# A transformer layer with causal attention, a shared expert and routed experts

A Trainium2 kernel in raw Bass, and a series of changes to it. Each change is traced through the code, then its result is given.

The kernel normalises 2,048 token rows, projects them to queries, keys, values and gate logits, applies rotary factors, and runs causal attention over 16 batch-and-group units with the row maximum subtracted before `Exp`. `route` picks two of 16 experts per token and builds one-hot matrices whose matmuls give the gather indices and weights of 47 tiles; a shared expert and the output projection write `out`, and the expert tiles are then added to it by indirect DMA. Each engine has a `Lane` that records operations, and each recorded operation carries the tokens (semaphore and count) it waits for. `order` interleaves generator chains by estimated time, `free` holds the tokens that release each of the eight PSUM banks, and `issue` emits every lane in its recorded order. SBUF tiles are stacked; the bytes of `rope` and `inner` are used again by later tiles once their `ExitStack` is closed.

## The inputs

The reference program's inputs, by name, type and shape:

~~~text
L0_attn_x: float32 [4, 512, 256]
L0_attn_Wq: float32 [256, 256]
L0_attn_Wk: float32 [64, 256]
L0_attn_Wv: float32 [64, 256]
L0_attn_Wp: float32 [256, 256]
L0_ffn_gate_w: float32 [16, 256]
L0_ffn_w_gate_up: float32 [16, 256, 352]
L0_ffn_w_down: float32 [16, 176, 256]
L0_ffn_shared_gate_up: float32 [256, 704]
L0_ffn_shared_down: float32 [352, 256]
~~~

## The kernel

This version passes the check below.

~~~python
from contextlib import ExitStack
import numpy as np
import concourse.bass as bass
from concourse import mybir
F32 = mybir.dt.float32
F32R = mybir.dt.float32r
BF16 = mybir.dt.bfloat16
I32 = mybir.dt.int32
U32 = mybir.dt.uint32
ALU = mybir.AluOpType
ACT = mybir.ActivationFunctionType
AX = mybir.AxisListType.X
P = 128
NB, T, D = 4, 512, 256
NT = NB * T // P
NE, NI, NS = 16, 176, 352
HI = NI // 2
NTILE = 2 * NB * T // P + NE - 1
CW = 256 + 64 + 64 + NE
NEG = -3.0e38
EPS = 1e-5
SH = (128, 128, 96)
WHEN = {}
def ready(*after):
    t = 0
    for tok in after:
        if isinstance(tok, list):
            t = max(t, ready(*tok))
        else:
            t = max(t, WHEN[tok[0].name, tok[1]])
    return t
class Lane:
    def __init__(self, sem):
        self.sem, self.n, self.ops, self.t = sem, 0, [], 0
    def do(self, fn, *after, ns=100):
        self.n += 1
        self.ops.append((after, fn, self.sem, 1))
        self.t = max(self.t, ready(*after)) + ns
        WHEN[self.sem.name, self.n] = self.t + 230
        return (self.sem, self.n)
    def dma(self, fn, count, *after, ns=60, lat=2300):
        count.n += 16
        self.ops.append((after, fn, count.sem, 16))
        self.t = max(self.t, ready(*after)) + ns
        WHEN[count.sem.name, count.n] = self.t + lat
        return (count.sem, count.n)
    def wait(self, *after):
        self.ops.append((after, None, None, 0))
    def issue(self, eng):
        reached = {}
        for after, fn, sem, inc in self.ops:
            for tok in after:
                for s, v in tok if isinstance(tok, list) else [tok]:
                    if reached.get(s.name, 0) < v:
                        eng.wait_ge(s, v)
                        reached[s.name] = v
            if fn is not None:
                fn(eng).then_inc(sem, inc)
class Count:
    def __init__(self, sem):
        self.sem, self.n = sem, 0
def build(nc, a):
    WHEN.clear()
    with ExitStack() as ctx:
        def sb(name, shape, dt, where=ctx):
            return where.enter_context(nc.sbuf_tensor("t_" + name, shape, dt))
        def sem(name):
            return ctx.enter_context(nc.semaphore("s_" + name))
        def counts(name, n):
            return [Count(sem(f"{name}{i}")) for i in range(n)]
        pe, dve, act, pool, sp = (Lane(sem(n)) for n in ("pe", "dve", "act", "pool", "sp"))
        xn_d = nc.dram_tensor("xn_d", (NB * T, D), F32).ap()
        ps = ctx.enter_context(nc.psum_tensor("ps", [P, 8, 512], F32))
        free = [[] for _ in range(8)]
        wcat = sb("wcat", [P, 2, CW], F32)
        wp = sb("wp", [P, 2, D], F32)
        wsg = sb("wsg", [P, 2, 2 * NS], F32)
        wsd = sb("wsd", [P, 3, D], F32)
        idf = sb("idf", [P, P], F32)
        idb = sb("idb", [P, P], BF16)
        idr = sb("idr", [P, P], F32R)
        cmask = sb("cmask", [P, P], BF16)
        tri = sb("tri", [P, P], BF16)
        oneb = sb("oneb", [P, P], BF16)
        cosv = sb("cosv", [P, 4, 16], F32)
        sinv = sb("sinv", [P, 4, 16], F32)
        iota = sb("iota", [P, P], F32)
        iof = sb("iof", [P, 64], F32)
        tri16 = sb("tri16", [P, NE, NE], F32)
        pcol = sb("pcol", [P, 1], F32)
        pcol2 = sb("pcol2", [P, 1], F32)
        xnT = sb("xnT", [P, 2, NB * T], F32)
        vaug = sb("vaug", [P, NT, 4, 32], F32)
        att = sb("att", [P, NT, D], F32)
        stt = sb("stt", [P, NT, 6], F32)
        mv = sb("mv", [P, NT, 2], F32)
        ve = sb("ve", [P, NT], F32)
        sd = sb("sd", [P, NT], F32)
        r0 = sb("r0", [P, NT], F32)
        r1 = sb("r1", [P, NT], F32)
        rs = sb("rs", [P, NT], F32)
        lg = sb("lg", [P, NT, NE], F32)
        m8 = sb("m8", [P, NT, 8], F32)
        i8 = sb("i8", [P, NT, 8], U32)
        ef = sb("ef", [P, 2, NT], F32)
        zz = sb("zz", [P, NT], F32)
        rz = sb("rz", [P, NT], F32)
        e2 = sb("e2", [P, NT], F32)
        ne = sb("ne", [P, NE], F32)
        nt = sb("nt", [P, NE], F32)
        off = sb("off", [P, NE], F32)
        cend = sb("cend", [P, NE], F32)
        phf = sb("phf", [P, 2 * NT], F32)
        plf = sb("plf", [P, 2 * NT], F32)
        tokv = sb("tokv", [P, 2 * NT], F32)
        wv = sb("wv", [P, 2, NT], F32)
        gw = sb("gw", [P, 2 * NTILE], F32)
        gidx = sb("gidx", [P, NTILE], U32)
        sidx = sb("sidx", [P, NTILE], U32)
        es = sb("es", [1, NTILE], F32)
        eo = sb("eo", [1, 2, NTILE], I32)
        oT = sb("oT", [P, 2, 512], F32)
        rd = sb("rd", [P, 2, 4, 4], F32)
        mhl = sb("mhl", [P, 2, 4, 8], F32R)
        nm = sb("nm", [P, 2, 4, 4], F32)
        mT = sb("mT", [8, 2, 512], F32)
        rope = ExitStack()
        t1 = sb("t1", [P, 2, 20, 16], F32, rope)
        t2 = sb("t2", [P, 2, 20, 16], F32, rope)
        rq = sb("rq", [P, 2, 20, 16], F32, rope)
        rope.close()
        A1 = sb("A1", [P, 2, NT, NE], F32)
        Ab = sb("Ab", [P, NT, NE], BF16)
        lz = sb("lz", [P, NT, NE], F32)
        pe_ = sb("pe_", [P, NT, NE], F32)
        pq = sb("pq", [P, 2, NT, NE], F32)
        gt = sb("gt", [P, NE, NE], F32)
        ec = sb("ec", [1, NTILE, NE], F32)
        ohp = sb("ohp", [P, 2, P], F32)
        oht = sb("oht", [P, 2, 2 * NTILE], F32)
        ph = sb("ph", [P, 2 * NT], U32)
        pl = sb("pl", [P, 2 * NT], U32)
        posu = sb("posu", [P, 2 * NT], U32)
        posf = sb("posf", [P, 2, NT], F32)
        sg = sb("sg", [P, 2, NS], F32)
        hh = sb("hh", [P, 2, NS], F32)
        hT = sb("hT", [P, 2, 3, P], F32)
        xr = sb("xr", [P, 2, D], F32)
        aT = sb("aT", [P, 2, 2, P], F32)
        fo = sb("fo", [P, 2, D], F32)
        inner = ExitStack()
        qst = sb("qst", [P, 8, 16, 64], F32R, inner)
        kst = sb("kst", [P, 8, 4, 64], F32R, inner)
        xb = sb("xb", [P, 2, 4, D], F32, inner)
        xn = sb("xn", [P, 4, D], F32, inner)
        sq = sb("sq", [P, 3, P], F32, inner)
        QS = sb("QS", [P, 3, 4, 512], F32R, inner)
        KS = sb("KS", [P, 3, 512], F32R, inner)
        PT = sb("PT", [P, 3, 4, 512], F32, inner)
        inner.close()
        wgu = sb("wgu", [P, NE, 2, 2 * NI], F32)
        wdn = sb("wdn", [HI, NE, 2, D], F32)
        XG = 4
        xg = sb("xg", [P, XG, D], F32)
        xgT = sb("xgT", [P, 2, 2, P], F32)
        YR = 3
        yo = sb("yo", [P, YR, D], F32)
        c_x = counts("x", 4)
        c_w = Count(sem("w"))
        c_k = Count(sem("k"))
        c_l = Count(sem("l"))
        c_z = Count(sem("z"))
        c_s = Count(sem("s"))
        x_v = a["x"].rearrange("(b i p) d -> b p i d", i=4, p=P)
        ld_x = [None] * 4
        def load_x(b, *after):
            ld_x[b] = sp.dma(lambda e: e.dma_start(xb[:, b % 2, :, :], x_v[b]), c_x[b], *after)
        load_x(0)
        w_ok = sp.dma(lambda e: e.dma_start(wcat[:], a["wcat"].rearrange("(k p) n -> p k n", p=P)), c_w)
        id_ok = sp.dma(lambda e: e.dma_start(idf[:], a["idf"]), c_l)
        load_x(1)
        for t, n in ((cosv, "cosv"), (sinv, "sinv"), (sq, "sq"), (iof, "iof"), (tri16, "tri16"), (pcol, "pcol"), (pcol2, "pcol2")):
            k_ok = sp.dma(lambda e, t=t, n=n: e.dma_start(t[:], a[n]), c_k)
        sp.dma(lambda e: e.dma_start(wp[:], a["wpT"].rearrange("(k p) n -> p k n", p=P)), c_s)
        sp.dma(lambda e: e.dma_start(wsg[:], a["wsg"].rearrange("(k p) n -> p k n", p=P)), c_s)
        sp.dma(lambda e: e.dma_start(wsd[:, 0:2, :], a["wsd"][0:256, :].rearrange("(k p) n -> p k n", p=P)), c_s)
        s_ok = sp.dma(lambda e: e.dma_start(wsd[0:96, 2, :], a["wsd"][256:NS, :]), c_s)
        dve.do(lambda e: e.tensor_copy(idb[:], idf[:]), id_ok)
        idr_ok = dve.do(lambda e: e.tensor_copy(idr[:], idf[:]), id_ok)
        for n, t in enumerate((cmask, tri, iota)):
            sq_ok = dve.do(lambda e, n=n, t=t: e.tensor_copy(t[:], sq[:, n, :]), k_ok)
        v_one = pool.do(lambda e: e.memset(vaug[:, :, :, 16:32], 1.0))
        b_one = pool.do(lambda e: e.memset(oneb[:], 1.0))
        k_one = [dve.do(lambda e, s=s: e.memset(KS[64:66, s, :].bitcast(F32), 1.0)) for s in range(3)]
        ring = [0, 1, 4, 5, 7]
        def take(bank=None):
            return bank if bank is not None else min(ring, key=lambda k: ready(free[k]))
        def at(after, bank=None):
            return lambda: max(ready(*after), ready(free[bank]) if bank is not None else
                               min(ready(free[k]) for k in ring))
        def blocked(cond, then):
            return lambda: None if cond() else then()
        def order(chains, until):
            live = [[g, next(g, "end")] for g in chains]
            need = [c for c, u in zip(live, until) if u]
            while any(c[1] != "end" for c in need):
                best = None
                for c in live:
                    t = None if c[1] == "end" else c[1]()
                    if t is not None:
                        t = max(t, pe.t + 80)
                        if best is None or t < best[0]:
                            best = (t, c)
                best[1][1] = next(best[1][0], "end")
        c_xn = counts("xn", NB)
        xn_ok = [None] * NT
        xn_wr = [None] * NB
        xT_ok = [None] * NT
        xn_read = [None] * NB
        q_read = [None] * 16
        k_read = [None] * 16
        rot_free = [None, None]
        qk_ok = [None] * NT
        v_ok = [None] * NT
        lg_ok = [None] * NT
        rq_free = [[], []]
        n_ok = [None] * NB
        def stats(b):
            s = slice(4 * b, 4 * b + 4)
            for j in range(4):
                st = dve.do(lambda e, j=j: e.bn_stats(out=stt[:, 4 * b + j, :], in_=xb[:, b % 2, j, :]), ld_x[b])
            for j in range(4):
                ag = dve.do(lambda e, j=j: e.bn_aggr(out=mv[:, 4 * b + j, :], in_=stt[:, 4 * b + j, :]), st)
            v = dve.do(lambda e: e.tensor_scalar(ve[:, s], mv[:, s, 1], EPS, None, ALU.add), ag)
            q = act.do(lambda e: e.activation(sd[:, s], ve[:, s], ACT.Sqrt), v)
            c = dve.do(lambda e: e.reciprocal(r0[:, s], sd[:, s]), q)
            c = dve.do(lambda e: e.tensor_tensor(r1[:, s], r0[:, s], r0[:, s], ALU.mult), c)
            c = dve.do(lambda e: e.tensor_tensor(r1[:, s], r1[:, s], ve[:, s], ALU.mult), c)
            c = dve.do(lambda e: e.tensor_scalar(r1[:, s], r1[:, s], -0.5, 1.5, ALU.mult, ALU.add), c)
            n_ok[b] = dve.do(lambda e: e.tensor_tensor(rs[:, s], r1[:, s], r0[:, s], ALU.mult), c)
        def norm(b):
            prior = [xn_wr[b - 1], xn_read[b - 1]] if b >= 1 else []
            for j in range(4):
                i = 4 * b + j
                xn_ok[i] = dve.do(lambda e, j=j, i=i: e.tensor_scalar(
                    xn[:, j, :], xb[:, b % 2, j, :], mv[:, i, 0:1], rs[:, i:i + 1], ALU.subtract, ALU.mult),
                    n_ok[b], *prior, ns=323)
            xn_wr[b] = sp.dma(lambda e: e.dma_start(
                xn_d.rearrange("(b i p) d -> b p i d", i=4, p=P)[b], xn[:]), c_xn[b], xn_ok[4 * b + 3])
        def turn(pair, bank):
            b, j = pair // 2, 2 * (pair % 2)
            for n in range(4):
                last = pe.do(lambda e, n=n: e.transpose(
                    ps[:, bank, n * P:(n + 1) * P],
                    xn[:, j + n % 2, (n // 2) * P:(n // 2 + 1) * P], idf[:]),
                    id_ok, xn_ok[2 * pair + 1], free[bank], ns=107)
            xn_read[b] = last
            c0 = 2 * pair * P
            ok = act.do(lambda e: e.copy(xnT[:, :, c0:c0 + 2 * P],
                                         ps[:, bank, :].rearrange("p (k t) -> p k t", k=2)), last, ns=478)
            free[bank] = [ok]
            xT_ok[2 * pair] = xT_ok[2 * pair + 1] = ok
        def project(i, bank):
            for k in range(2):
                mm = pe.do(lambda e, k=k: e.matmul(ps[:, bank, 0:CW], xnT[:, k, i * P:(i + 1) * P], wcat[:, k, :],
                                                   start=k == 0, stop=k == 1), w_ok, xT_ok[i], free[bank], ns=667)
            qk = ps[:, bank, 0:320].rearrange("p (h d) -> p h d", d=16)
            s, z = i % 2, i % 8
            cs = cosv[:, i % 4, :].unsqueeze(1).broadcast_to([P, 20, 16])
            dve.do(lambda e: e.tensor_tensor(t1[:, s], qk, cs, ALU.mult), mm, k_ok, ns=402)
            for o in range(2):
                sn = sinv[:, i % 4, 8 * o:8 * o + 8].unsqueeze(1).broadcast_to([P, 20, 8])
                d = dve.do(lambda e, o=o, sn=sn: e.tensor_tensor(
                    t2[:, s, :, 8 * o:8 * o + 8], qk[:, :, 8 - 8 * o:16 - 8 * o], sn, ALU.mult), mm, ns=235)
            v_ok[i] = act.do(lambda e: e.copy(
                vaug[:, i, :, 0:16], ps[:, bank, 320:384].rearrange("p (h d) -> p h d", d=16)), d)
            lg_ok[i] = act.do(lambda e: e.copy(lg[:, i, :], ps[:, bank, 384:CW]), d)
            free[bank] = [d, lg_ok[i]]
            old = [q_read[4 * (i // 4 - 2) + 3], k_read[4 * (i // 4 - 2) + 3]] if i >= 8 else []
            c = dve.do(lambda e: e.tensor_tensor(rq[:, s], t1[:, s], t2[:, s], ALU.add), d, rq_free[s], ns=402)
            qq = qst[:, z].rearrange("p h (r d) -> p h r d", d=16)
            q2 = rq[:, s, 0:16, :].unsqueeze(2).broadcast_to([P, 16, 2, 16])
            h1 = act.do(lambda e: e.copy(qq[:, :, 0:4:2, :], q2), c, *old, ns=520)
            kk = kst[:, z].rearrange("p h (r d) -> p h r d", d=16)
            h2 = act.do(lambda e: e.copy(
                kk[:, :, 0:4:3, :], rq[:, s, 16:20, :].unsqueeze(2).broadcast_to([P, 4, 2, 16])), c, *old, ns=200)
            pool.do(lambda e: e.tensor_tensor(qq[:, :, 1:4:2, :], q2, qq[:, :, 0:4:2, :].bitcast(F32),
                                              ALU.subtract), h1, ns=1225)
            qk_ok[i] = pool.do(lambda e: e.tensor_tensor(
                kk[:, :, 1:3, :], rq[:, s, 16:20, :].unsqueeze(2).broadcast_to([P, 4, 2, 16]),
                kk[:, :, 0:1, :].bitcast(F32).broadcast_to([P, 4, 2, 16]), ALU.subtract), h2, ns=417)
            rq_free[s] = [qk_ok[i]]
        def batch(b, banks):
            if b >= 1:
                yield blocked(lambda: xn_read[b - 1] is None or n_ok[b] is None, lambda: dve.t)
                norm(b)
            for p in range(2):
                bank = banks[p] if banks else None
                yield at([xn_ok[4 * b + 2 * p + 1]], bank)
                turn(2 * b + p, take(bank))
            for j in range(4):
                bank = banks[2 + j] if banks else None
                if b >= 2:
                    yield blocked(lambda: k_read[4 * (b - 2) + 3] is None, lambda: 0)
                yield at([xT_ok[4 * b + j]], bank)
                project(4 * b + j, take(bank))
        c_m = counts("m", 3)
        c_mt = [None] * 16
        st_read = [None] * 16
        pt_free = [[], [], []]
        npt = [0]
        o_ok = [None] * 16
        att_ok = [None] * 16
        mT_free = [[], []]
        dups, nm_ok = {}, {}
        def turn_qk(u):
            b, g, r = u // 4, u % 4, u % 3
            yield blocked(lambda: qk_ok[4 * b + 3] is None or (u >= 3 and st_read[u - 3] is None), lambda: 0)
            prior = [st_read[u - 3]] if u >= 3 else []
            got = []
            for hp in range(2):
                yield at([qk_ok[4 * b + 3]])
                bk = take()
                for tb in range(4):
                    z = (4 * b + tb) % 8
                    h = 4 * g + 2 * hp
                    src = qst[:, z, h:h + 2, :].rearrange("p h r -> p (h r)")
                    last = pe.do(lambda e, src=src, tb=tb, bk=bk: e.transpose(
                        ps[:, bk, tb * P:(tb + 1) * P].bitcast(F32R), src, idr[:]),
                        qk_ok[4 * b + tb], idr_ok, free[bk], ns=55)
                if hp == 1:
                    q_read[u] = last
                c1 = act.do(lambda e, hp=hp, bk=bk: e.copy(QS[0:64, r, 2 * hp, :], ps[0:64, bk, :]),
                            last, *prior, ns=478)
                c2 = dve.do(lambda e, hp=hp, bk=bk: e.tensor_copy(QS[0:64, r, 2 * hp + 1, :], ps[64:128, bk, :]),
                            last, *prior, ns=598)
                free[bk] = [c1, c2]
                got += [c1, c2]
            yield at([qk_ok[4 * b + 3]])
            bk = take()
            for tb in range(4):
                z = (4 * b + tb) % 8
                last = pe.do(lambda e, tb=tb, z=z, bk=bk: e.transpose(
                    ps[0:64, bk, tb * P:(tb + 1) * P].bitcast(F32R), kst[:, z, g, :], idr[:]), free[bk], ns=55)
            k_read[u] = last
            c1 = act.do(lambda e, bk=bk: e.copy(KS[0:64, r, :], ps[0:64, bk, :]), last, *prior, ns=478)
            free[bk] = [c1]
            dups[u] = got + [c1]
        def scores(u):
            r, w = u % 3, u % 2
            yield blocked(lambda: u not in dups or (u >= 2 and c_mt[u - 2] is None), lambda: 0)
            for tb in range(4):
                n = (tb + 1) * P
                per = 4 // (tb + 1) if tb < 2 else 1
                for h0 in range(0, 4, per):
                    yield at(dups[u])
                    bank = take()
                    view = ps[:, bank, 0:per * n].rearrange("p (j n) -> p j n", n=n)
                    mk = cmask[:].unsqueeze(1).broadcast_to([P, per, P])
                    pe.do(lambda e, view=view, mk=mk, n=n: e.matmul(
                        view[:, :, n - P:n], idb[:], mk, start=True, stop=True, skip_group_check=True),
                        sq_ok, free[bank], ns=per * 55)
                    for j in range(per):
                        mm = pe.do(lambda e, j=j, h0=h0, tb=tb, n=n, bank=bank: e.matmul(
                            ps[:, bank, j * n:(j + 1) * n], QS[0:64, r, h0 + j, tb * P:(tb + 1) * P], KS[0:64, r, 0:n],
                            start=False, stop=True, skip_group_check=True), dups[u], ns=n / 2.4)
                    d = dve.do(lambda e, view=view, tb=tb, h0=h0, per=per: e.tensor_reduce(
                        out=nm[:, w, tb, h0:h0 + per], in_=view, axis=AX, op=ALU.max, negate=True), mm,
                        ns=60 + per * n)
                    free[bank] = [d]
            mr = mhl[:, w]
            c = dve.do(lambda e: e.tensor_copy(mr[:, :, 0:4], nm[:, w]), d)
            c = dve.do(lambda e: e.tensor_tensor(mr[:, :, 4:8], nm[:, w], mr[:, :, 0:4].bitcast(F32), ALU.subtract), c)
            nm_ok[u] = c
        def shift(u):
            r, w = u % 3, u % 2
            yield blocked(lambda: u not in nm_ok, lambda: 0)
            c = nm_ok[u]
            yield at([c])
            bk = take()
            for tb in range(4):
                last = pe.do(lambda e, tb=tb, bk=bk: e.transpose(
                    ps[0:8, bk, tb * P:(tb + 1) * P].bitcast(F32R), mhl[:, w, tb, :], idr[:]), c, free[bk], ns=55)
            c = dve.do(lambda e, bk=bk: e.tensor_copy(mT[:, w, :], ps[0:8, bk, :]), last, mT_free[w], ns=598)
            free[bk] = [c]
            for half in range(2):
                c_mt[u] = sp.dma(lambda e, half=half: e.dma_start(
                    QS[64 + half:65 + half, r, :, :].bitcast(F32),
                    mT[4 * half:4 * half + 4, w, :]), c_m[r], c)
            mT_free[w] = [c_mt[u]]
        sel, chunk = {}, {}
        nw = [0]
        def attend(u):
            r = u % 3
            yield blocked(lambda: c_mt[u] is None, lambda: 0)
            for sb_ in range(4):
                n = 512 - sb_ * P
                chunk[u, sb_] = cs = npt[0] % 3
                yield blocked(lambda: nw[0] < npt[0] - 2, lambda: 0)
                npt[0] += 1
                nh = (1, 1, 2, 4)[sb_]
                for h0 in range(0, 4, nh):
                    yield at([c_mt[u]])
                    bk = take()
                    for j in range(nh):
                        mm = pe.do(lambda e, j=j, bk=bk, n=n, sb_=sb_, h0=h0: e.matmul(
                            ps[:, bk, j * n:(j + 1) * n], KS[0:66, r, sb_ * P:(sb_ + 1) * P],
                            QS[0:66, r, h0 + j, sb_ * P:512], start=True, stop=True),
                            free[bk], c_mt[u], k_one[r], ns=n / 2.4)
                    ex = act.do(lambda e, bk=bk, cs=cs, h0=h0, nh=nh, n=n: e.activation(
                        PT[:, cs, h0:h0 + nh, 0:n], ps[:, bk, 0:nh * n].rearrange("p (h n) -> p h n", n=n),
                        ACT.Exp, scale=0.25), mm, pt_free[cs], ns=60 + nh * n * 0.83)
                    free[bk] = [ex]
                sel[u, sb_] = pool.do(lambda e, cs=cs: e.affine_select(
                    out=PT[:, cs, :, 0:P], in_=PT[:, cs, :, 0:P], pattern=[[0, 4], [1, P]],
                    compare_op=ALU.is_ge, fill=0.0, base=0, channel_multiplier=-1), ex, ns=594)
            st_read[u] = mm
        def weigh(u):
            b, g = u // 4, u % 4
            yield blocked(lambda: u >= 2 and att_ok[u - 2] is None, lambda: 0)
            for sb_ in range(4):
                yield blocked(lambda: (u, sb_) not in sel, lambda: 0)
                yield at([sel[u, sb_]], 6)
                n0 = sb_ * P
                cs = chunk[u, sb_]
                for h in range(4):
                    mm = pe.do(lambda e, h=h, n0=n0, cs=cs, sb_=sb_: e.matmul(
                        ps[32 * h:32 * h + 32, 6, n0:512], vaug[:, 4 * b + sb_, g, :], PT[:, cs, h, 0:512 - n0],
                        start=sb_ == 0, stop=sb_ == 3), sel[u, sb_], v_one, v_ok[4 * b + sb_], free[6],
                        ns=(512 - n0) * 5 / 3 / 4 + 20)
                pt_free[cs] = [mm]
                nw[0] += 1
            o_ok[u] = act.do(lambda e: e.copy(oT[:, u % 2, :], ps[:, 6, :]), mm, ns=478)
            free[6] = [o_ok[u]]
        def settle(u):
            b, g, w = u // 4, u % 4, u % 2
            yield blocked(lambda: o_ok[u] is None, lambda: 0)
            yield at([o_ok[u]])
            bk = take()
            for tb in range(4):
                last = pe.do(lambda e, tb=tb: e.transpose(
                    ps[:, bk, tb * P:(tb + 1) * P], oT[:, w, tb * P:(tb + 1) * P], idf[:]), o_ok[u], free[bk], ns=107)
            v = ps[:, bk, :].rearrange("p (t h d) -> p t h d", h=4, d=32)
            c = dve.do(lambda e: e.reciprocal(rd[:, w], v[:, :, :, 16]), last, ns=165)
            c = dve.do(lambda e: e.tensor_tensor(
                att[:, 4 * b:4 * b + 4, 64 * g:64 * g + 64].rearrange("p t (h d) -> p t h d", d=16),
                v[:, :, :, 0:16], rd[:, w].unsqueeze(3).broadcast_to([P, 4, 4, 16]), ALU.mult), c, ns=335)
            free[bk] = [c]
            att_ok[u] = c
        g_ok = []
        p_ok = []
        e_ok = []
        def route():
            yield blocked(lambda: qk_ok[NT - 1] is None, lambda: dve.t)
            dve.wait(qk_ok[NT - 1], qk_ok[NT - 2])
            for i in range(NT):
                c = dve.do(lambda e, i=i: e.max(out=m8[:, i, :], in_=lg[:, i, :]), lg_ok[i])
            for i in range(NT):
                c = dve.do(lambda e, i=i: e.max_index(out=i8[:, i, :], in_max=m8[:, i, :], in_values=lg[:, i, :]), c)
            yield lambda: dve.t
            c1 = dve.do(lambda e: e.tensor_copy(ef[:, 0, :], i8[:, :, 0]), c)
            c1 = dve.do(lambda e: e.tensor_copy(ef[:, 1, :], i8[:, :, 1]), c)
            io16 = iof[:, 0:NE].unsqueeze(1).broadcast_to([P, NT, NE])
            for s in range(2):
                c = dve.do(lambda e, s=s: e.tensor_tensor(
                    A1[:, s], io16, ef[:, s, :].unsqueeze(2).broadcast_to([P, NT, NE]), ALU.is_equal), c1, k_ok)
            ab = dve.do(lambda e: e.tensor_tensor(Ab[:], A1[:, 0], A1[:, 1], ALU.add), c)
            yield lambda: dve.t
            c = dve.do(lambda e: e.tensor_tensor(
                lz[:], lg[:], m8[:, :, 0:1].broadcast_to([P, NT, NE]), ALU.subtract), c1)
            c3 = dve.do(lambda e: e.tensor_tensor(e2[:], m8[:, :, 1], m8[:, :, 0], ALU.subtract), c)
            x1 = act.do(lambda e: e.activation(lz[:], lz[:], ACT.Exp), c3)
            x2 = act.do(lambda e: e.activation(e2[:], e2[:], ACT.Exp), c3)
            c = dve.do(lambda e: e.tensor_reduce(out=zz[:], in_=lz[:], axis=AX, op=ALU.add), x1)
            c = dve.do(lambda e: e.reciprocal(rz[:], zz[:]), c)
            dve.do(lambda e: e.tensor_copy(wv[:, 0, :], rz[:]), c)
            w_ok2 = dve.do(lambda e: e.tensor_tensor(wv[:, 1, :], e2[:], rz[:], ALU.mult), c, x2)
            yield at([ab])
            rb = take()
            cb = min((k for k in ring if k != rb), key=lambda k: ready(free[k]))
            pe.do(lambda e: e.matmul(ps[:, rb, 0:256], tri[:], Ab[:].rearrange("p i e -> p (i e)"),
                                     start=True, stop=True, skip_group_check=True), ab, sq_ok, free[rb])
            for i in range(NT - 1):
                n = NT - 1 - i
                rr = pe.do(lambda e, i=i, n=n: e.matmul(
                    ps[:, rb, 16 * (i + 1):256].rearrange("p (i e) -> p i e", e=NE), oneb[:],
                    Ab[:, i:i + 1, :].broadcast_to([P, n, NE]), start=False, stop=True,
                    skip_group_check=True), b_one)
            for i in range(NT):
                nn = pe.do(lambda e, i=i: e.matmul(ps[:, cb, 0:NE], oneb[:], Ab[:, i, :],
                                                   start=i == 0, stop=i == NT - 1), free[cb])
            c = dve.do(lambda e: e.tensor_copy(ne[:], ps[:, cb, 0:NE]), nn)
            free[cb] = [c]
            c = dve.do(lambda e: e.tensor_tensor(
                gt[:], ne[:].unsqueeze(2).broadcast_to([P, NE, NE]),
                iof[:, 48:64].unsqueeze(1).broadcast_to([P, NE, NE]), ALU.is_gt), c)
            c = dve.do(lambda e: e.tensor_reduce(out=nt[:], in_=gt[:], axis=AX, op=ALU.add), c)
            c = dve.do(lambda e: e.tensor_tensor(
                gt[:], tri16[:], nt[:].unsqueeze(1).broadcast_to([P, NE, NE]), ALU.mult), c)
            c = dve.do(lambda e: e.tensor_reduce(out=off[:], in_=gt[:], axis=AX, op=ALU.add), c)
            co = dve.do(lambda e: e.tensor_tensor(cend[:], off[:], nt[:], ALU.add), c)
            c = dve.do(lambda e: e.scalar_tensor_tensor(
                out=pe_[:], in0=off[:].unsqueeze(1).broadcast_to([P, NT, NE]), scalar=128.0,
                in1=ps[:, rb, 0:256].rearrange("p (i e) -> p i e", e=NE), op0=ALU.mult, op1=ALU.add), rr, c)
            free[rb] = [c]
            for s in range(2):
                c2 = dve.do(lambda e, s=s: e.tensor_tensor(pq[:, s], A1[:, s], pe_[:], ALU.mult), c)
            for s in range(2):
                c = dve.do(lambda e, s=s: e.tensor_reduce(out=posf[:, s, :], in_=pq[:, s], axis=AX, op=ALU.add), c2)
            c = dve.do(lambda e: e.tensor_copy(posu[:], posf[:].rearrange("p s i -> p (s i)")), c)
            c1 = dve.do(lambda e: e.tensor_scalar(ph[:], posu[:], 7, None, ALU.logical_shift_right), c)
            c1 = dve.do(lambda e: e.tensor_scalar(pl[:], posu[:], 127, None, ALU.bitwise_and), c)
            c = dve.do(lambda e: e.tensor_copy(phf[:], ph[:]), c1)
            c = dve.do(lambda e: e.tensor_copy(plf[:], pl[:]), c1)
            yield lambda: dve.t
            k = dve.do(lambda e: e.tensor_tensor(
                ec[:], cend[0:1, :].unsqueeze(1).broadcast_to([1, NTILE, NE]),
                iof[0:1, 0:NTILE].unsqueeze(2).broadcast_to([1, NTILE, NE]), ALU.is_le), co)
            k = dve.do(lambda e: e.tensor_reduce(out=es[:], in_=ec[:], axis=AX, op=ALU.add), k)
            k = dve.do(lambda e: e.tensor_scalar(es[:], es[:], float(NE - 1), None, ALU.min), k)
            dve.do(lambda e: e.tensor_scalar(eo[:, 0, :], es[:], float(4 * NI), None, ALU.mult), k)
            e_ok.append(dve.do(lambda e: e.tensor_scalar(eo[:, 1, :], es[:], float(2 * D), None, ALU.mult), k))
            yield lambda: dve.t
            c = dve.do(lambda e: e.tensor_scalar(tokv[:], plf[:], -1.0, pcol2[:, 0:1], ALU.mult, ALU.add), c)
            c = dve.do(lambda e: e.tensor_tensor(
                tokv[:].rearrange("p (s i) -> p s i", s=2), tokv[:].rearrange("p (s i) -> p s i", s=2),
                iof[:, 48:64].unsqueeze(1).broadcast_to([P, 2, NT]), ALU.add), c)
            used = [[], []]
            wf = wv[:].rearrange("p s i -> p (s i)")
            for n0 in range(0, 2 * NT, 2):
                yield lambda: dve.t
                d = []
                for n in (n0, n0 + 1):
                    w = n % 2
                    dve.do(lambda e, n=n, w=w: e.tensor_scalar(
                        ohp[:, w, :], iota[:], plf[:, n:n + 1], None, ALU.is_equal), c, sq_ok, used[w])
                    dve.do(lambda e, n=n, w=w: e.tensor_scalar(
                        oht[:, w, 0:NTILE], iota[:, 0:NTILE], phf[:, n:n + 1], tokv[:, n:n + 1],
                        ALU.is_equal, ALU.mult))
                    d.append(dve.do(lambda e, n=n, w=w: e.tensor_scalar(
                        oht[:, w, NTILE:], iota[:, 0:NTILE], phf[:, n:n + 1], wf[:, n:n + 1],
                        ALU.is_equal, ALU.mult), w_ok2))
                yield at(d)
                bank = take()
                for n in (n0, n0 + 1):
                    w = n % 2
                    mm = pe.do(lambda e, n=n, w=w, bank=bank: e.matmul(
                        ps[:, bank, 0:2 * NTILE], ohp[:, w, :], oht[:, w, :], start=w == 0, stop=w == 1,
                        skip_group_check=True), d[w], free[bank], ns=157)
                    used[w] = [mm]
                if n0 == 0:
                    g1 = dve.do(lambda e, bank=bank: e.tensor_copy(gw[:], ps[:, bank, 0:2 * NTILE]), mm)
                else:
                    g1 = dve.do(lambda e, bank=bank: e.tensor_tensor(
                        gw[:], ps[:, bank, 0:2 * NTILE], gw[:], ALU.add), mm, g1)
                free[bank] = [g1]
            gf = gw[:, 0:NTILE]
            c = dve.do(lambda e: e.tensor_scalar(
                gf, gf, pcol[:, 0:1], float(NB * T), ALU.add, ALU.add), g1)
            p_ok.append(dve.do(lambda e: e.tensor_copy(sidx[:], gf), c))
            c = dve.do(lambda e: e.tensor_scalar(gf, gf, float(NB * T - 1), None, ALU.min), p_ok[-1])
            g_ok.append(dve.do(lambda e: e.tensor_copy(gidx[:], gf), c))
        c_xr = counts("xr", 2)
        c_o = counts("o", 2)
        xr_free = [[], []]
        hh_free = [[], []]
        hT_free = [[], []]
        aT_free = [[], []]
        o_wr = [None] * NT
        def shared(i, ga, gb, hb, ab, smooth):
            w = i % 2
            yield blocked(lambda: att_ok[4 * (i // 4) + 3] is None, lambda: 0)
            ld = sp.dma(lambda e: e.dma_start(xr[:, w, :], a["x"][i * P:(i + 1) * P, :]), c_xr[w], xr_free[w])
            for half, bank in ((0, ga), (1, gb)):
                for k in range(2):
                    yield at([s_ok], bank)
                    mm = pe.do(lambda e, k=k, half=half, bank=bank: e.matmul(
                        ps[:, bank, 0:NS], xnT[:, k, i * P:(i + 1) * P], wsg[:, k, half * NS:(half + 1) * NS],
                        start=k == 0, stop=k == 1), s_ok, free[bank], ns=587)
                    if k == 1:
                        free[bank] = [mm]
            if smooth:
                si = act.do(lambda e: e.activation(sg[:, w, :], ps[:, ga, 0:NS], ACT.Tanh, scale=0.5),
                            mm, hh_free[w], ns=344)
                m1 = dve.do(lambda e: e.scalar_tensor_tensor(
                    out=sg[:, w, :], in0=sg[:, w, :], scalar=1.0, in1=ps[:, ga, 0:NS], op0=ALU.add, op1=ALU.mult),
                    si, ns=435)
                mu = dve.do(lambda e: e.scalar_tensor_tensor(
                    out=hh[:, w, :], in0=ps[:, gb, 0:NS], scalar=0.5, in1=sg[:, w, :],
                    op0=ALU.mult, op1=ALU.mult), m1, hh_free[w], ns=435)
            else:
                m1 = si = act.do(lambda e: e.activation(sg[:, w, :], ps[:, ga, 0:NS], ACT.Silu), mm, hh_free[w], ns=344)
                mu = dve.do(lambda e: e.tensor_tensor(hh[:, w, :], sg[:, w, :], ps[:, gb, 0:NS], ALU.mult),
                            si, hh_free[w], ns=435)
            free[ga], free[gb] = [m1], [mu]
            yield at([mu], hb)
            for k, n in enumerate(SH):
                last = pe.do(lambda e, k=k, n=n: e.transpose(
                    ps[0:n, hb, k * P:(k + 1) * P], hh[:, w, 128 * k:128 * k + n], idf[:]), mu, free[hb], ns=107)
            hh_free[w] = [last]
            c1 = act.do(lambda e: e.copy(hT[:, w, 0:2, :], ps[:, hb, 0:256].rearrange("p (k t) -> p k t", t=P)),
                        last, hT_free[w], ns=264)
            c1 = act.do(lambda e: e.copy(hT[0:96, w, 2, :], ps[0:96, hb, 256:384]), last, ns=158)
            free[hb] = [c1]
            yield at([att_ok[4 * (i // 4) + 3]], ab)
            for k in range(2):
                last = pe.do(lambda e, k=k: e.transpose(
                    ps[:, ab, k * P:(k + 1) * P], att[:, i, k * P:(k + 1) * P], idf[:]),
                    att_ok[4 * (i // 4) + 3], free[ab], ns=107)
            c2 = dve.do(lambda e: e.tensor_copy(aT[:, w], ps[:, ab, 0:256].rearrange("p (k t) -> p k t", t=P)),
                        last, aT_free[w], ns=331)
            for k, n in enumerate(SH):
                yield at([c1, c2], ab)
                pe.do(lambda e, k=k, n=n: e.matmul(
                    ps[:, ab, 256:512], hT[0:n, w, k, :], wsd[0:n, k, :], start=k == 0, stop=False), c1, c2, ns=427)
            for k in range(2):
                mm = pe.do(lambda e, k=k: e.matmul(ps[:, ab, 256:512], aT[:, w, k, :], wp[:, k, :],
                                                   start=False, stop=k == 1), ns=427)
            hT_free[w] = aT_free[w] = [mm]
            prior = [o_wr[i - 2]] if i >= 2 else [z_wr]
            c = dve.do(lambda e: e.tensor_tensor(fo[:, w, :], ps[:, ab, 256:512], xr[:, w, :], ALU.add),
                       mm, ld, *prior, ns=335)
            free[ab] = [c]
            xr_free[w] = [c]
            o_wr[i] = sp.dma(lambda e: e.dma_start(a["out"][i * P:(i + 1) * P, :], fo[:, w, :]), c_o[w], c)
        c_g = counts("g", XG)
        c_y = counts("y", YR)
        c_we = Count(sem("we"))
        xg_free = [[] for _ in range(XG)]
        gat = [None] * NTILE
        moe = [dict() for _ in range(NTILE)]
        y_wr = [None] * NTILE
        w_exp = []
        def load_up(*after):
            for e_ in range(NE):
                act.dma(lambda e, e_=e_: e.dma_start(
                    wgu[:, e_], a["wgu"][e_].rearrange("(k p) n -> p k n", p=P)), c_we, *after)
        def load_down(*after):
            for e_ in range(NE):
                t = sp.dma(lambda e, e_=e_: e.dma_start(
                    wdn[:, e_], a["wdn"][e_].rearrange("(k p) n -> p k n", p=HI)), c_we, *after)
            w_exp.append(t)
        def gather(n):
            s = n % XG
            gat[n] = pool.dma(lambda e, n=n: e.indirect_dma_start(
                out=xg[:, s, :], out_offset=None, in_=xn_d,
                in_offset=bass.IndirectOffsetOnAxis(ap=gidx[:, n:n + 1], axis=0)), c_g[s], g_ok, xn_wr, xg_free[s])
        def moe_in(n):
            w, bank = n % 2, 2 + n % 2
            for k in range(2):
                last = pe.do(lambda e, k=k: e.transpose(
                    ps[:, bank, k * P:(k + 1) * P], xg[:, n % XG, k * P:(k + 1) * P], idf[:]), gat[n], free[bank])
            xg_free[n % XG] = [last]
            c = act.do(lambda e: e.copy(xgT[:, w], ps[:, bank, 0:256].rearrange("p (k t) -> p k t", t=P)), last)
            free[bank] = [c]
            moe[n]["x"] = c
        def moe_up(n):
            w, bank = n % 2, n % 2
            cell = {}
            def first(e):
                cell["v"] = e.value_load(eo[0:1, 0, n:n + 1], min_val=0, max_val=(NE - 1) * 4 * NI)
                return mul(e, 0)
            def mul(e, k):
                r = wgu[:].rearrange("p e k n -> p (e k n)")[:, bass.ds(cell["v"] + k * 2 * NI, 2 * NI)]
                return e.matmul(ps[:, bank, 0:2 * NI], xgT[:, w, k, :], r, start=k == 0, stop=k == 1)
            pe.do(first, e_ok, w_exp, moe[n]["x"], free[bank])
            mm = pe.do(lambda e: mul(e, 1))
            si = act.do(lambda e: e.activation(sg[:, w, 0:NI], ps[:, bank, 0:NI], ACT.Silu), mm)
            mu = dve.do(lambda e: e.tensor_tensor(hh[:, w, 0:NI], sg[:, w, 0:NI], ps[:, bank, NI:2 * NI], ALU.mult), si)
            free[bank] = [mu]
            moe[n]["h"] = mu
        def moe_turn(n):
            w, bank = n % 2, 4 + n % 2
            for k in range(2):
                last = pe.do(lambda e, k=k: e.transpose(
                    ps[0:HI, bank, k * P:(k + 1) * P], hh[:, w, HI * k:HI * k + HI], idf[:]), moe[n]["h"], free[bank])
            c = dve.do(lambda e: e.tensor_copy(
                hT[0:HI, w, 0:2, :], ps[0:HI, bank, 0:256].rearrange("p (k t) -> p k t", t=P)), last)
            free[bank] = [c]
            moe[n]["t"] = c
        def moe_down(n):
            w, bank, s = n % 2, 6 + n % 2, n % YR
            cell = {}
            def first(e):
                cell["v"] = e.value_load(eo[0:1, 1, n:n + 1], min_val=0, max_val=(NE - 1) * 2 * D)
                return mul(e, 0)
            def mul(e, k):
                r = wdn[:].rearrange("p e k n -> p (e k n)")[:, bass.ds(cell["v"] + k * D, D)]
                return e.matmul(ps[:, bank, 0:D], hT[0:HI, w, k, :], r, start=k == 0, stop=k == 1)
            pe.do(first, moe[n]["t"], free[bank])
            mm = pe.do(lambda e: mul(e, 1))
            prior = [y_wr[n - YR]] if n >= YR else []
            c = dve.do(lambda e: e.tensor_scalar(
                yo[:, s, :], ps[:, bank, 0:D], gw[:, NTILE + n:NTILE + n + 1], None, ALU.mult), mm, *prior)
            free[bank] = [c]
            moe[n]["y"] = c
        def scatter(n):
            s = n % YR
            before = [y_wr[n - 1]] if n else [z_wr, o_wr[NT - 1], o_wr[NT - 2]]
            y_wr[n] = pool.dma(lambda e: e.indirect_dma_start(
                out=a["out"], out_offset=bass.IndirectOffsetOnAxis(ap=sidx[:, n:n + 1], axis=0),
                in_=yo[:, s, :], in_offset=None, compute_op=ALU.add), c_y[s], p_ok, moe[n]["y"], before)
        def chain(*gens):
            for g in gens:
                yield from g
        zero_ok = pool.do(lambda e: e.memset(fo[:, 0, :], 0.0))
        z_wr = sp.dma(lambda e: e.dma_start(a["out"][NB * T:NB * T + P, :], fo[:, 0, :]), c_z, zero_ok)
        def front():
            yield from batch(0, [7, 6, 4, 5, 0, 1])
            yield from batch(1, None)
            load_x(3, xn_ok[7])
            yield lambda: dve.t
            stats(2)
            yield lambda: dve.t
            stats(3)
            yield from batch(2, None)
            yield from batch(3, None)
        def shifts():
            for u in range(16):
                yield from shift(u)
            yield lambda: ready(c_mt[15])
            act.wait(q_read[15], k_read[15], xn_ok[15], c_mt[15])
            load_up()
        EARLY = 11
        stats(0)
        norm(0)
        load_x(2, xn_ok[3])
        stats(1)
        order([chain(*[attend(u) for u in range(16)]), chain(*[weigh(u) for u in range(16)]),
               chain(*[settle(u) for u in range(16)]), shifts(), front(),
               chain(*[scores(u) for u in range(16)]), chain(*[turn_qk(u) for u in range(16)]), route(),
               chain(*[shared(i, 2, 3, 2, 3, True) for i in range(EARLY)])], [1] * 9)
        over = [st_read[15], q_read[15], k_read[15], *pt_free[0], *pt_free[1], *pt_free[2], xn_wr[3]]
        for lane in (sp, pool, act, dve):
            lane.wait(over)
        load_down()
        for n in range(XG):
            gather(n)
        late = [shared(i, 2 * (i % 2), 2 * (i % 2) + 1, 4 + i % 2, 6 + i % 2, False) for i in range(EARLY, NT)]
        order([chain(*late[0::2]), chain(*late[1::2])], [1, 1])
        moe_in(0)
        moe_in(1)
        for n in range(NTILE + 1):
            if n >= 1:
                moe_turn(n - 1)
            if n < NTILE:
                moe_up(n)
            if n >= 1:
                moe_down(n - 1)
                scatter(n - 1)
            if n + 2 < NTILE:
                moe_in(n + 2)
                if n + XG < NTILE:
                    gather(n + XG)
        sp.wait(y_wr[NTILE - 1])
        block = ctx.enter_context(nc.Block())
        block.sync(lambda e: sp.issue(e))
        block.gpsimd(lambda e: pool.issue(e))
        block.scalar(lambda e: act.issue(e))
        block.vector(lambda e: dve.issue(e))
        block.tensor(lambda e: pe.issue(e))
def constants():
    half = 8
    inv = (np.float32(1.0) / np.float32(10000.0) ** (np.arange(half, dtype=np.float32) / np.float32(half)))
    ang = np.arange(T, dtype=np.float32)[:, None] * inv.astype(np.float32)[None, :]
    cos, sin = np.cos(ang).astype(np.float32), np.sin(ang).astype(np.float32)
    cosv = np.concatenate([cos, cos], 1).reshape(4, P, 16).transpose(1, 0, 2)
    sinv = np.concatenate([-sin, sin], 1).reshape(4, P, 16).transpose(1, 0, 2)
    r = np.arange(P)
    iof = np.concatenate([np.arange(48), np.arange(16) * 128]).astype(np.float32)
    e = np.arange(NE)
    return {
        "idf": np.eye(P, dtype=np.float32),
        "sq": np.stack([np.where(r[None, :] > r[:, None], NEG, 0.0), r[:, None] < r[None, :],
                        np.broadcast_to(r, (P, P))], axis=1).astype(np.float32),
        "iof": np.broadcast_to(iof, (P, 64)).astype(np.float32),
        "tri16": np.broadcast_to((e[None, :] < e[:, None]), (P, NE, NE)).astype(np.float32),
        "pcol": r[:, None].astype(np.float32),
        "pcol2": (r[:, None] - NB * T).astype(np.float32),
        "cosv": cosv,
        "sinv": sinv,
    }
def kernel(L0_attn_x, L0_attn_Wq, L0_attn_Wk, L0_attn_Wv, L0_attn_Wp, L0_ffn_gate_w, L0_ffn_w_gate_up,
           L0_ffn_w_down, L0_ffn_shared_gate_up, L0_ffn_shared_down):
    import concourse.bacc as bacc
    from concourse.bass_utils import run_bass_kernel_spmd
    f = np.asarray
    arrays = {
        "x": f(L0_attn_x).reshape(NB * T, D),
        "wcat": np.concatenate([f(L0_attn_Wq).T, f(L0_attn_Wk).T, f(L0_attn_Wv).T, f(L0_ffn_gate_w).T], axis=1),
        "wpT": f(L0_attn_Wp).T,
        "wgu": f(L0_ffn_w_gate_up),
        "wdn": f(L0_ffn_w_down),
        "wsg": f(L0_ffn_shared_gate_up),
        "wsd": f(L0_ffn_shared_down),
        **constants(),
    }
    nc = bacc.Bacc("TRN2", target_bir_lowering=False, num_devices=1)
    ins, aps = {}, {}
    for n, v in arrays.items():
        v = np.ascontiguousarray(v)
        ins["in_" + n] = v
        aps[n] = nc.dram_tensor("in_" + n, v.shape, mybir.dt.from_np(v.dtype), kind="ExternalInput").ap()
    aps["out"] = nc.dram_tensor("out_0", (NB * T + P, D), F32, kind="ExternalOutput").ap()
    build(nc, aps)
    r = run_bass_kernel_spmd(nc, [ins], core_ids=[0])
    return r.results[0]["out_0"][:NB * T].reshape(NB, T, D)
~~~

## The check

Each version is built for the chip and then run in the instruction-level simulator with its race detector on. The run must end, and the outputs must be finite and agree with the reference within bounds. A version can fail by a data race (a PSUM bank conflict among them), a semaphore race, a deadlock, NaN or inf, wrong values, a read of memory that it has not written, or a refusal by the build. The simulator fills memory that was never written with NaN and refuses most reads of bytes that still belong to an earlier tile.

## Change 1, to the kernel above

~~~diff
--- before.py
+++ after.py
@@ -136,8 +136,8 @@
         pq = sb("pq", [P, 2, NT, NE], F32)
         gt = sb("gt", [P, NE, NE], F32)
         ec = sb("ec", [1, NTILE, NE], F32)
-        ohp = sb("ohp", [P, 2, P], F32)
-        oht = sb("oht", [P, 2, 2 * NTILE], F32)
+        ohp = sb("ohp", [P, 4, P], F32)
+        oht = sb("oht", [P, 4, 2 * NTILE], F32)
         ph = sb("ph", [P, 2 * NT], U32)
         pl = sb("pl", [P, 2 * NT], U32)
         posu = sb("posu", [P, 2 * NT], U32)
@@ -525,13 +525,13 @@
             c = dve.do(lambda e: e.tensor_tensor(
                 tokv[:].rearrange("p (s i) -> p s i", s=2), tokv[:].rearrange("p (s i) -> p s i", s=2),
                 iof[:, 48:64].unsqueeze(1).broadcast_to([P, 2, NT]), ALU.add), c)
-            used = [[], []]
+            used = [[], [], [], []]
             wf = wv[:].rearrange("p s i -> p (s i)")
             for n0 in range(0, 2 * NT, 2):
                 yield lambda: dve.t
                 d = []
                 for n in (n0, n0 + 1):
-                    w = n % 2
+                    w = n % 4
                     dve.do(lambda e, n=n, w=w: e.tensor_scalar(
                         ohp[:, w, :], iota[:], plf[:, n:n + 1], None, ALU.is_equal), c, sq_ok, used[w])
                     dve.do(lambda e, n=n, w=w: e.tensor_scalar(
@@ -543,10 +543,10 @@
                 yield at(d)
                 bank = take()
                 for n in (n0, n0 + 1):
-                    w = n % 2
+                    w = n % 4
                     mm = pe.do(lambda e, n=n, w=w, bank=bank: e.matmul(
-                        ps[:, bank, 0:2 * NTILE], ohp[:, w, :], oht[:, w, :], start=w == 0, stop=w == 1,
-                        skip_group_check=True), d[w], free[bank], ns=157)
+                        ps[:, bank, 0:2 * NTILE], ohp[:, w, :], oht[:, w, :], start=n % 2 == 0, stop=n % 2 == 1,
+                        skip_group_check=True), d[n % 2], free[bank], ns=157)
                     used[w] = [mm]
                 if n0 == 0:
                     g1 = dve.do(lambda e, bank=bank: e.tensor_copy(gw[:], ps[:, bank, 0:2 * NTILE]), mm)
@@ -727,8 +727,8 @@
         load_x(2, xn_ok[3])
         stats(1)
         order([chain(*[attend(u) for u in range(16)]), chain(*[weigh(u) for u in range(16)]),
-               chain(*[settle(u) for u in range(16)]), shifts(), front(),
-               chain(*[scores(u) for u in range(16)]), chain(*[turn_qk(u) for u in range(16)]), route(),
+               chain(*[settle(u) for u in range(16)]), shifts(), route(),
+               chain(*[scores(u) for u in range(16)]), chain(*[turn_qk(u) for u in range(16)]), front(),
                chain(*[shared(i, 2, 3, 2, 3, True) for i in range(EARLY)])], [1] * 9)
         over = [st_read[15], q_read[15], k_read[15], *pt_free[0], *pt_free[1], *pt_free[2], xn_wr[3]]
         for lane in (sp, pool, act, dve):
~~~

The change gives `ohp` and `oht` four slots instead of two, indexes them and `used` by `n % 4`, derives `start`, `stop` and `d` from `n % 2`, and swaps `route()` and `front()` in `order`. Two things are to be checked: whether the larger tiles together with those of `inner` fit in an SBUF partition, and whether each slot is rewritten only after the matmul recorded in `used[w]`.

`ohp` grows from 2 × 128 × 4 = 1,024 to 2,048 bytes per partition. `oht`, with `NTILE` = 47, grows from 752 (768 when padded to 32 bytes) to 4 × 94 × 4 = 1,504. `rope` is closed before `A1`, so its 7,680 bytes are used again. With that padding, the tiles open when `inner` begins take 102,944 bytes. From `qst` to `KS`, `inner` adds 85,504, which puts `PT` behind 188,448 bytes of tiles. The Trainium skill's SBUF page gives 224 KiB per partition less 16 KiB of descriptor scratch, which is 212,992 bytes. At most 24,544 bytes remain, and `PT` needs 3 × 4 × 512 × 4 = 24,576. It cannot be placed.

In `route`, `dve` and `pe` both use `w = n % 4`. From `n` = 4 on, the `ohp` write for `n` waits on `used[w]`, set by the matmul of `n - 4`, and both `oht` writes follow it on the same queue. Slot reuse is ordered, but the allocation of `PT` comes before any of these operations is recorded.

Verdict: the build refuses it.

Result: the version was refused by the build.

~~~text
AssertionError: ran out of SBUF while allocating tensor t_PT (dt.float32[128, 3, 4, 512]); need 24576B, have 24384B (base=204960, top=229344)
  line 805, in kernel: build(nc, aps)
  line 159, in build: PT = sb("PT", [P, 3, 4, 512], F32, inner)
  line 66, in sb: return where.enter_context(nc.sbuf_tensor("t_" + name, shape, dt))
~~~

## Change 2, to the kernel above

~~~diff
--- before.py
+++ after.py
@@ -457,7 +457,7 @@
                 c = dve.do(lambda e, i=i: e.max(out=m8[:, i, :], in_=lg[:, i, :]), lg_ok[i])
             for i in range(NT):
                 c = dve.do(lambda e, i=i: e.max_index(out=i8[:, i, :], in_max=m8[:, i, :], in_values=lg[:, i, :]), c)
-            yield lambda: dve.t
+            yield lambda: dve.t - 1000
             c1 = dve.do(lambda e: e.tensor_copy(ef[:, 0, :], i8[:, :, 0]), c)
             c1 = dve.do(lambda e: e.tensor_copy(ef[:, 1, :], i8[:, :, 1]), c)
             io16 = iof[:, 0:NE].unsqueeze(1).broadcast_to([P, NT, NE])
@@ -465,7 +465,7 @@
                 c = dve.do(lambda e, s=s: e.tensor_tensor(
                     A1[:, s], io16, ef[:, s, :].unsqueeze(2).broadcast_to([P, NT, NE]), ALU.is_equal), c1, k_ok)
             ab = dve.do(lambda e: e.tensor_tensor(Ab[:], A1[:, 0], A1[:, 1], ALU.add), c)
-            yield lambda: dve.t
+            yield lambda: dve.t - 1000
             c = dve.do(lambda e: e.tensor_tensor(
                 lz[:], lg[:], m8[:, :, 0:1].broadcast_to([P, NT, NE]), ALU.subtract), c1)
             c3 = dve.do(lambda e: e.tensor_tensor(e2[:], m8[:, :, 1], m8[:, :, 0], ALU.subtract), c)
@@ -512,7 +512,7 @@
             c1 = dve.do(lambda e: e.tensor_scalar(pl[:], posu[:], 127, None, ALU.bitwise_and), c)
             c = dve.do(lambda e: e.tensor_copy(phf[:], ph[:]), c1)
             c = dve.do(lambda e: e.tensor_copy(plf[:], pl[:]), c1)
-            yield lambda: dve.t
+            yield lambda: dve.t - 1000
             k = dve.do(lambda e: e.tensor_tensor(
                 ec[:], cend[0:1, :].unsqueeze(1).broadcast_to([1, NTILE, NE]),
                 iof[0:1, 0:NTILE].unsqueeze(2).broadcast_to([1, NTILE, NE]), ALU.is_le), co)
~~~

The change makes three of the yields in `route` return `dve.t - 1000` instead of `dve.t`, so `order` may resume those steps earlier relative to the other chains. Two things are to be checked: whether each resumed step of `route` waits on tokens covering everything it reads and overwrites, and whether the new interleaving leaves the five lanes without a cycle of semaphore waits.

Before the first changed yield, `route` records `dve.wait(qk_ok[NT - 1], qk_ok[NT - 2])`. Those are the last `pool` reads of both `rq` slots, and they follow the `act` copies and the `dve` add that reads `t1` and `t2`. `A1`, `Ab` and `lz` reuse bytes of `rope` and are written behind that wait. The `ef` copies wait on `c`, the last `max_index`. `lz` waits on `c1`, and the `lg_ok` waits of `e.max` precede it on `dve`; both `Exp` operations wait on `c3`, and the second `wv` write waits on `x2`. `ec` waits on `co`, and the reduce, the `min` and both `eo` writes wait on `k`. Every step is covered by tokens.

`order` uses the number from these yields to pick the next chain, after `max(t, pe.t + 80)`, and for nothing else. A token exists once its `do` or `dma` has been recorded, and each lane issues in recorded order, so every wait points backwards in one recording sequence and no circle can form. Between `rb = take()` and `free[rb] = [c]` there is no yield, so no other chain enters that bank unguarded.

Verdict: it passes the check.

Result: the version passed the check.

## Change 3, to the kernel above

~~~diff
--- before.py
+++ after.py
@@ -135,9 +135,11 @@
         pe_ = sb("pe_", [P, NT, NE], F32)
         pq = sb("pq", [P, 2, NT, NE], F32)
         gt = sb("gt", [P, NE, NE], F32)
-        ec = sb("ec", [1, NTILE, NE], F32)
-        ohp = sb("ohp", [P, 2, P], F32)
-        oht = sb("oht", [P, 2, 2 * NTILE], F32)
+        early = ExitStack()
+        ec = sb("ec", [1, NTILE, NE], F32, early)
+        early.close()
+        ohp = sb("ohp", [P, 4, P], F32)
+        oht = sb("oht", [P, 4, 2 * NTILE], F32)
         ph = sb("ph", [P, 2 * NT], U32)
         pl = sb("pl", [P, 2 * NT], U32)
         posu = sb("posu", [P, 2 * NT], U32)
@@ -525,7 +527,7 @@
             c = dve.do(lambda e: e.tensor_tensor(
                 tokv[:].rearrange("p (s i) -> p s i", s=2), tokv[:].rearrange("p (s i) -> p s i", s=2),
                 iof[:, 48:64].unsqueeze(1).broadcast_to([P, 2, NT]), ALU.add), c)
-            used = [[], []]
+            used = [[], [], [], []]
             wf = wv[:].rearrange("p s i -> p (s i)")
             for n0 in range(0, 2 * NT, 2):
                 yield lambda: dve.t
@@ -543,10 +545,10 @@
                 yield at(d)
                 bank = take()
                 for n in (n0, n0 + 1):
-                    w = n % 2
+                    w = n % 4
                     mm = pe.do(lambda e, n=n, w=w, bank=bank: e.matmul(
-                        ps[:, bank, 0:2 * NTILE], ohp[:, w, :], oht[:, w, :], start=w == 0, stop=w == 1,
-                        skip_group_check=True), d[w], free[bank], ns=157)
+                        ps[:, bank, 0:2 * NTILE], ohp[:, w, :], oht[:, w, :], start=n % 2 == 0, stop=n % 2 == 1,
+                        skip_group_check=True), d[n % 2], free[bank], ns=157)
                     used[w] = [mm]
                 if n0 == 0:
                     g1 = dve.do(lambda e, bank=bank: e.tensor_copy(gw[:], ps[:, bank, 0:2 * NTILE]), mm)
@@ -727,8 +729,8 @@
         load_x(2, xn_ok[3])
         stats(1)
         order([chain(*[attend(u) for u in range(16)]), chain(*[weigh(u) for u in range(16)]),
-               chain(*[settle(u) for u in range(16)]), shifts(), front(),
-               chain(*[scores(u) for u in range(16)]), chain(*[turn_qk(u) for u in range(16)]), route(),
+               chain(*[settle(u) for u in range(16)]), shifts(), route(),
+               chain(*[scores(u) for u in range(16)]), chain(*[turn_qk(u) for u in range(16)]), front(),
                chain(*[shared(i, 2, 3, 2, 3, True) for i in range(EARLY)])], [1] * 9)
         over = [st_read[15], q_read[15], k_read[15], *pt_free[0], *pt_free[1], *pt_free[2], xn_wr[3]]
         for lane in (sp, pool, act, dve):
~~~

The change frees `ec` right after allocation, gives `ohp`, `oht` and `used` four slots, indexes the matmuls by `n % 4`, and swaps `route()` and `front()` in `order`. Two things are to be checked: whether every access to `ec` has finished before a tile sharing its bytes is written, and whether each matmul reads the `ohp` and `oht` slots that `dve` wrote for its `n`.

`ec` takes 47 × 16 × 4 = 3,008 bytes, and after `early.close()` `ohp` starts at its first byte, with `oht` following at byte 2,048. `dve` writes `ec` with `ALU.is_le` and reduces it into `es`. The `ALU.min` operation waits on the reduce's token `k`, and the `ohp` writes are recorded later on the same lane. The accesses to `ec` have finished before its bytes are rewritten.

The `dve` loop keeps `w = n % 2`, so its writes to `ohp` and `oht` reach slots 0 and 1 only. The matmul uses `w = n % 4`. For `n` = 0 and 1 the slots agree. For `n` = 2, `dve` writes slot 0 of both tiles and `pe` waits on `d[0]`, the token of the last of those writes, then reads `ohp[:, 2, :]`. Those are bytes 1,024 to 1,535, which on partition 0 still hold `ec` rows 16 to 23 and on the other partitions were never written. The read is refused there. On a chip, 16 of the 32 matmuls would read slots that `dve` had not written, and their sums would go into `gw`.

Verdict: it reads memory that it has not written, or goes out of bounds.

Result: the version read memory that it had not written, or went out of bounds.

~~~text
RuntimeError: Attempt to read data for sbuf tensor t_ohp (id: 68) accessed memory that's potentially conflicting with
  - t_ec (line 66, 
~~~
